# A decoder layer: Mamba block, attention over context, gated feed-forward

A Trainium2 kernel in raw Bass, and a series of changes to it. Each change is traced through the code, then its result is given.

The kernel runs one decoder layer as a series of phases, among them mamba_in, mamba_scan, kv_project, attention and feed_forward, each with one instruction stream per engine. Operands of the large products are split into a hi part and a lo remainder, and the tensor engine multiplies the parts with three_passes into PSUM. Many weight and activation tiles alternate between two slots s, so that loading, splitting and multiplying of neighbouring tiles overlap. Semaphore counts order every hand-over between engines. Some counts are raised once at the start so that a wait on tile n stands for an earlier use of the same slot.

## The inputs

The reference program's inputs, by name, type and shape:

~~~text
x: float32 [2, 512, 1024]
ctx_4096: float32 [2, 1024, 1024]
L0_attn_in_proj_w: float32 [1024, 4096]
L0_attn_conv_w: float32 [2048, 4]
L0_attn_conv_b: float32 [2048]
L0_attn_x_proj_w: float32 [96, 2048]
L0_attn_dt_proj_w: float32 [2048, 64]
L0_attn_dt_bias: float32 [2048]
L0_attn_A_log: float32 [2048, 16]
L0_attn_D_param: float32 [2048]
L0_attn_out_proj_w: float32 [1024, 2048]
L0_attn_dt_ln_w: float32 [64]
L0_attn_B_ln_w: float32 [16]
L0_attn_C_ln_w: float32 [16]
L0_xattn_Wq: float32 [1536, 1024]
L0_xattn_Wk: float32 [384, 1024]
L0_xattn_Wv: float32 [384, 1024]
L0_xattn_Wo: float32 [1024, 1536]
L0_ffn_w1: float32 [3584, 1024]
L0_ffn_w1_scale: float32 [28, 8]
L0_ffn_w3: float32 [3584, 1024]
L0_ffn_w3_scale: float32 [28, 8]
L0_ffn_w2: float32 [1024, 3584]
L0_ffn_w2_scale: float32 [8, 28]
~~~

## The kernel

This version passes the check below. Parts that the changes do not touch are left out, as marked.

~~~python
from contextlib import ExitStack
import numpy as np
import concourse.bass as bass
from concourse import mybir
F32 = mybir.dt.float32
F32R = mybir.dt.float32r
ALU = mybir.AluOpType
ACT = mybir.ActivationFunctionType
AX_X = mybir.AxisListType.X
P = 128
B, L, H = 2, 512, 1024
TOK = B * L
HT = H // P
DIN, NS, R, KC = 2048, 16, 64, 4
IT = DIN // P
E = R + 2 * NS
CTX = 1024
NH, KV, HD = 16, 4, 96
G = NH // KV
S = CTX + L
ST = S // P
QT = L // P
FF = 3584
FT = FF // P
CF = 4
FC = FT // CF
RMS_EPS, LN_EPS = 1e-6, 1e-5
BASE = 16640
TOP = 229344
class Phase:
    def __init__(self, nc):
        self.nc, self.banks, self.sems = nc, ExitStack(), []
    def bank(self, name, shape):
        return self.banks.enter_context(self.nc.psum_tensor(name, shape, F32))
    def sem(self, name):
        self.sems.append(self.nc.alloc_semaphore(name))
        return self.sems[-1]
    def release(self):
        for s in self.sems:
            self.nc.sync.sem_clear(s)
            self.nc.release_semaphore(s)
# ... lines 42 to 54 left out
def f32(ap):
    return ap.bitcast(F32)
# ... lines 57 to 60 left out
def mamba_in(nc, res, d, xc, ssm_n):
    sb = Arena(nc, "in")
    def sem(n):
        return res.sem("in_" + n)
# ... lines 65 to 72 left out
    pre = [sb(f"pre{s}", [P, B, L]) for s in range(2)]
    xpw = sb("xpw", [P, IT, E])
    xpw_hi = [sb(f"xpw_hi{s}", [P, E], F32R) for s in range(2)]
    xpw_lo = [sb(f"xpw_lo{s}", [P, E], F32R) for s in range(2)]
    cw = sb("cw", [P, IT, KC])
    cb = sb("cb", [P, IT])
# ... lines 79 to 96 left out
    w_hi_done, w_lo_done = sem("w_hi_done"), sem("w_lo_done")
    init_done, zeroed = sem("init_done"), sem("zeroed")
    main_done, xz_done, conv_step = sem("main_done"), sem("xz_done"), sem("conv_step")
    xc_done, xc_hi_done, xc_lo_done = sem("xc_done"), sem("xc_hi_done"), sem("xc_lo_done")
    xpw_hi_done, xpw_done, xproj_done = sem("xpw_hi_done"), sem("xpw_done"), sem("xproj_done")
    ssm_done, sq_done, ms_done = sem("ssm_done"), sem("sq_done"), sem("ms_done")
    rms_done, rr_done, n_done = sem("rms_done"), sem("rr_done"), sem("n_done")
    XP_LAST = IT + 1
    xc4 = xc[:].rearrange("p (b i) l -> p b i l", b=B)
    with nc.Block() as block:
        @block.sync
        def _(sp):
            for s in range(2):
                sp.dma_start(w[s][:], d["w_x"][s]).then_inc(w_ld[s], 16)
                for k in range(4 * s, 4 * s + 4):
                    sp.dma_start(x[:, k], d["x_t"][k]).then_inc(x_ld[k], 16)
            sp.dma_start(cw[:], d["conv_w"]).then_inc(par_ld, 16)
            sp.dma_start(cb[:], d["conv_b"]).then_inc(par_ld, 16)
            sp.dma_start(xpw[:], d["x_proj"]).then_inc(par_ld, 16)
            sp.dma_start(meanw[:], d["mean_w"]).then_inc(par_ld, 16)
            sp.dma_start(lnw[0:R], d["dt_ln"]).then_inc(par_ld, 16)
            sp.dma_start(lnw[R:R + NS], d["b_ln"]).then_inc(par_ld, 16)
            sp.dma_start(lnw[R + NS:E], d["c_ln"]).then_inc(par_ld, 16)
            with sp.Fori(0, IT // 2) as j:
                for s in range(2):
                    sp.wait_ge(w_lo_done, 2 * j + s + 1)
                    sp.dma_start(w[s][:], d["w_x"][(2 * j + s + 2) % IT]).then_inc(w_ld[s], 16)
            sp.wait_ge(n_done, 1)
            sp.dma_start(d["bc"].rearrange("b r l -> r b l"),
                         ssm_n[R:E].rearrange("r (b l) -> r b l", b=B)).then_inc(bc_st, 16)
            sp.wait_ge(bc_st, 16)
            for s in range(2):
                sp.wait_ge(w_ld[s], 16 * (IT // 2 + 1))
        @block.scalar
        def _(act):
            def split_w(s, load, tile):
                act.wait_ge(w_ld[s], load)
                nc.scalar.activation(w_hi[s][:], w[s][:], ACT.Copy).then_inc(w_hi_done, 1)
            act.sem_inc(xz_done, 1)
            split_w(0, 16, 0)
            for k in range(HT):
                act.wait_ge(x_ld[k], 16)
                nc.scalar.activation(x_hi[:, k], x[:, k], ACT.Copy).then_inc(x_hi_done, 1)
            act.wait_ge(init_done, 3)
            with act.Fori(0, IT // 2) as j:
                for s in range(2):
                    m = 2 * j + s
                    act.wait_ge(main_done, m)
                    split_w(1 - s, 16 * (j + 1 + s), m + 1)
                    act.wait_ge(main_done, m + 1)
                    act.wait_ge(conv_step, 8 * j)
                    nc.scalar.activation(xz[s][:, :, KC - 1:], ps[s][:], ACT.Copy).then_inc(xz_done, 1)
                    act.wait_ge(conv_step, 4 * m + 4)
                    nc.scalar.activation(xc4[:, :, m, :], pre[s][:], ACT.Silu).then_inc(xc_done, 1)
                    act.wait_ge(zeroed, 5)
                    act.wait_ge(xproj_done, m)
                    act.wait_ge(xc_done, m + 1)
                    nc.scalar.activation(xc_hi[s][:], xc4[:, :, m, :], ACT.Copy).then_inc(xc_hi_done, 1)
            act.wait_ge(xproj_done, XP_LAST)
            nc.scalar.activation(ssm[:], ps_xp[:], ACT.Copy).then_inc(ssm_done, 1)
            nc.scalar.activation(sq[:], ps_xp[:], ACT.Square).then_inc(sq_done, 1)
            act.wait_ge(ms_done, 1)
            nc.scalar.activation(rms[:], ps_ms[:], ACT.Sqrt, bias=eps[:, 0:1]).then_inc(rms_done, 1)
        @block.vector
        def _(dve):
            def split_w(s, n):
                dve.wait_ge(w_hi_done, n)
                nc.vector.tensor_tensor(w_lo[s][:], w[s][:], f32(w_hi[s][:]), ALU.subtract).then_inc(w_lo_done, 1)
            for s in range(2):
                nc.vector.memset(xz[s][:, :, 0:KC - 1], 0.0).then_inc(init_done, 1)
            nc.vector.memset(eps[:], RMS_EPS).then_inc(init_done, 1)
            nc.vector.memset(zero[:].bitcast(F32), 0.0).then_inc(zeroed, 1)
            nc.vector.memset(xpw_hi[1][:].bitcast(F32), 0.0).then_inc(zeroed, 1)
            nc.vector.memset(xpw_lo[1][:].bitcast(F32), 0.0).then_inc(zeroed, 1)
            nc.vector.memset(xc_hi[1][:].bitcast(F32), 0.0).then_inc(zeroed, 1)
            nc.vector.memset(xc_lo[1][:].bitcast(F32), 0.0).then_inc(zeroed, 1)
            split_w(0, 1)
            for k in range(HT):
                dve.wait_ge(x_hi_done, k + 1)
                nc.vector.tensor_tensor(x_lo[:, k], x[:, k], f32(x_hi[:, k]), ALU.subtract).then_inc(x_lo_done, 1)
            dve.wait_ge(par_ld, 16 * 7)
            with dve.Fori(0, IT // 2) as j:
                for s in range(2):
                    m = 2 * j + s
                    dve.wait_ge(main_done, m)
                    split_w(1 - s, m + 2)
                    dve.wait_ge(xpw_hi_done, m + 1)
                    nc.vector.tensor_tensor(xpw_lo[s][:], xpw[:, m, :], f32(xpw_hi[s][:]),
                                            ALU.subtract).then_inc(xpw_done, 1)
                    dve.wait_ge(xz_done, m + 2)
                    dve.wait_ge(xc_done, 2 * j)
                    nc.vector.tensor_scalar(acc[s][:], xz[s][:, :, 0:L], cw[:, m, 0:1], cb[:, bass.ds(m, 1)],
                                            ALU.mult, ALU.add).then_inc(conv_step, 1)
                    for t in range(1, KC):
                        a, o = (acc, pre) if t % 2 else (pre, acc)
                        dve.wait_ge(conv_step, 4 * m + t)
                        nc.vector.scalar_tensor_tensor(o[s][:], xz[s][:, :, t:t + L], cw[:, m, t:t + 1], a[s][:],
                                                       ALU.mult, ALU.add).then_inc(conv_step, 1)
                    dve.wait_ge(xc_hi_done, m + 1)
                    nc.vector.tensor_tensor(xc_lo[s][:], xc4[:, :, m, :], f32(xc_hi[s][:]),
                                            ALU.subtract).then_inc(xc_lo_done, 1)
            dve.wait_ge(rms_done, 1)
            nc.vector.reciprocal(sq[:], rms[:]).then_inc(rr_done, 1)
            dve.wait_ge(rr_done, 1)
            nc.vector.scalar_tensor_tensor(ssm_n[:], ssm[:].rearrange("e b l -> e (b l)"), lnw[:, 0:1],
                                           sq[:].rearrange("e b l -> e (b l)"),
                                           ALU.mult, ALU.mult).then_inc(n_done, 1)
        @block.gpsimd
        def _(pool):
            pool.wait_ge(par_ld, 16 * 7)
            pool.wait_ge(zeroed, 5)
            with pool.Fori(0, IT // 2) as j:
                for s in range(2):
                    m = 2 * j + s
                    pool.wait_ge(xproj_done, m)
                    nc.gpsimd.tensor_copy(xpw_hi[s][:], xpw[:, m, :]).then_inc(xpw_hi_done, 1)
        @block.tensor
        def _(pe):
            def main(m, s):
                pe.wait_ge(w_lo_done, m + 1)
                pe.wait_ge(xz_done, m)
                for k in range(HT):
                    pe.wait_ge(x_lo_done, k + 1)
                    for b in range(B):
                        c = slice(b * L, (b + 1) * L)
                        last = three_passes(nc, ps[s][:, b], w_hi[s][:, k], w_lo[s][:, k], x_hi[:, k, c], x_lo[:, k, c],
                                            k == 0, k == HT - 1)
                last.then_inc(main_done, 1)
            def xproj(s, ready, stop=False):
                pe.wait_ge(xc_lo_done, ready)
                pe.wait_ge(xpw_done, ready)
                for b in range(B):
                    last = three_passes(nc, ps_xp[:, b], xpw_hi[s][:], xpw_lo[s][:], xc_hi[s][:, b], xc_lo[s][:, b],
                                        False, stop)
                last.then_inc(xproj_done, 1)
            pe.wait_ge(zeroed, 5)
            pe.wait_ge(x_lo_done, 1)
            for b in range(B):
                nc.tensor.matmul(ps_xp[:, b], zero[:, 0:E], x_hi[:, 0, 0:L], start=True, stop=False)
            with pe.Fori(0, IT // 2) as j:
                for s in range(2):
                    main(2 * j + s, s)
                    xproj(1 - s, 2 * j + s)
            xproj(1, IT, stop=True)
            pe.wait_ge(sq_done, 1)
            pe.wait_ge(par_ld, 16 * 7)
            for b in range(B):
                last = nc.tensor.matmul(ps_ms[:, b], meanw[:], sq[:, b], start=True, stop=True)
            last.then_inc(ms_done, 1)
def mamba_scan(nc, res, d, xc, ssm_n):
# ... lines 247 to 249 left out
    NIT = B * IT
    NK = NS // 2
    CH = 4
# ... lines 253 to 290 left out
    with nc.Block() as block:
        @block.sync
        def _(sp):
            sp.dma_start(a_exp[:, 0:IT, :], d["a_log"]).then_inc(par_ld, 16)
            sp.dma_start(a_exp[:, IT:NIT, :], d["a_log"]).then_inc(par_ld, 16)
            for b in range(B):
                sp.dma_start(dt_b[:, b * IT:(b + 1) * IT], d["dt_bias"]).then_inc(par_ld, 16)
                sp.dma_start(d_p[:, b * IT:(b + 1) * IT], d["d_param"]).then_inc(par_ld, 16)
            sp.dma_start(ident[:], d["ident"]).then_inc(par_ld, 16)
            def load_w(it, s):
                sp.wait_ge(z_mm, 2 * (it // 2))
                i = it % IT
                sp.dma_start(dtw[s][:], d["dt_w"][i]).then_inc(wz_ld[s], 16)
                sp.dma_start(wz[s][:], d["w_z"][i]).then_inc(wz_ld[s], 16)
            with sp.Fori(0, B) as b:
                sp.wait_ge(z_mm, IT * b)
                sp.dma_start(xb[:], d["x_tb"][b]).then_inc(x_ld, 16)
                for s in range(2):
                    load_w(IT * b + s, s)
                for c in range(NS // CH):
                    sp.wait_ge(dbx_ready, b * (NK * (IT - 1) + (c + 1) * CH // 2))
                    sp.wait_ge(g_ready, b * (NK * (IT - 1) + (c + 1) * CH // 2))
                    n = c * CH
                    sp.dma_start(b_bc[:, n:n + CH], d["bc"][b, n:n + CH].partition_broadcast(P)).then_inc(bc_ld[c], 16)
                    sp.dma_start(c_bc[:, n:n + CH],
                                 d["bc"][b, NS + n:NS + n + CH].partition_broadcast(P)).then_inc(bc_ld[c], 16)
                with sp.Fori(1, IT // 2) as j:
                    for s in range(2):
                        load_w(IT * b + 2 * j + s, s)
            load_w(NIT, 0)
# ... lines 321 to 364 left out
        def _(dve):
# ... lines 366 to 418 left out
            after(NIT, 0)
        @block.gpsimd
        def _(pool):
            def before(it):
                pool.wait_ge(dd_done, it + 1)
                nc.gpsimd.tensor_tensor(dd[:], ee[:], dd[:], ALU.subtract).then_inc(cc_done, 1)
                pool.wait_ge(l_done, it + 1)
                pool.wait_ge(rl_done, it + 1)
                nc.gpsimd.tensor_tensor(ll[:], ll[:], rl[:], ALU.add).then_inc(lr_done, 1)
            before(0)
            with pool.Fori(0, NIT // 2) as j:
                for s in range(2):
                    it = 2 * j + s
                    pool.wait_ge(u_done, it + 1)
                    for k in range(NK):
                        if k % 2 == 0:
                            pool.wait_ge(bc_ld[k // 2], 32 * (it // IT + 1))
                        pool.wait_ge(pair_free, NK * it + k + 1)
                        nc.gpsimd.tensor_tensor(dbx[k % 2][:], u[s][:].unsqueeze(1).to_broadcast([P, 2, L]),
                                                b_bc[:, 2 * k:2 * k + 2], ALU.mult).then_inc(dbx_ready, 1)
                        if k == 5:
                            before(it + 1)
# ... lines 441 to 476 left out
class Norm:
# ... lines 478 to 491 left out
    def setup(self):
        self.nc.vector.memset(self.mean_w[:], 1.0 / H).then_inc(self.set, 1)
        self.nc.vector.memset(self.eps[:], LN_EPS).then_inc(self.set, 1)
# ... lines 495 to 507 left out
    def scalar(self, act):
        for m in range(HT):
            act.wait_ge(self.c_done, m + 1)
            if m >= 2:
                act.wait_ge(self.var_mm, m - 1)
            self.nc.scalar.activation(self.sq[m % 2][:], self.tile(m), ACT.Square).then_inc(self.sq_done, 1)
        act.wait_ge(self.var_mm, HT)
        act.wait_ge(self.set, 2)
        self.nc.scalar.activation(self.std[:], self.ps_var[:], ACT.Sqrt, bias=self.eps[:, 0:1]).then_inc(self.std_done, 1)
    def vector(self, dve):
        dve.wait_ge(self.mean_done, 1)
        for m in range(HT):
            self.nc.vector.tensor_tensor(self.tile(m), self.tile(m), self.ps_mean[:], ALU.subtract).then_inc(self.c_done, 1)
# ... lines 521 to 525 left out
        for m in range(HT):
            self.nc.vector.tensor_tensor(self.tile(m), self.tile(m), self.rstd[:], ALU.mult).then_inc(self.out_done, 1)
# ... lines 528 to 534 left out
    def tile(self, m):
        return self.v[:, m].rearrange("p (b l) -> p b l", b=B)
def project_add_norm(nc, res, phase, kt, act_src, w_dram, resid, out):
# ... lines 538 to 540 left out
    KH = kt // 2
    NT = 2 * HT
# ... lines 543 to 558 left out
    with nc.Block() as block:
        @block.sync
        def _(sp):
            for s in range(2):
                sp.dma_start(w[s][:], w_dram[s]).then_inc(w_ld[s], 16)
            with sp.Fori(0, kt // 2) as j:
                for s in range(2):
                    sp.wait_ge(a_lo_done, 2 * j)
                    sp.dma_start(a[s][:], act_src(2 * j + s)).then_inc(a_ld[s], 16)
            for m in range(HT):
                sp.dma_start(v[:, m], resid[m]).then_inc(v_ld, 16)
            with sp.Fori(0, HT - 1) as m:
                for s in range(2):
                    sp.wait_ge(w_lo_done, 2 * m + s + 1)
                    sp.dma_start(w[s][:], w_dram[2 * m + s + 2]).then_inc(w_ld[s], 16)
            ln.sync(sp, v, out)
        @block.scalar
        def _(act):
            def split_w(s, load):
                act.wait_ge(w_ld[s], load)
                nc.scalar.activation(w_hi[s][:], w[s][:], ACT.Copy).then_inc(w_hi_done, 1)
            split_w(0, 16)
            split_w(1, 16)
            with act.Fori(0, kt // 2) as j:
                for s in range(2):
                    act.wait_ge(a_ld[s], 16 * j + 16)
                    nc.scalar.activation(a_hi[:, 2 * j + s].rearrange("p (b l) -> p b l", b=B), a[s][:],
                                         ACT.Copy).then_inc(a_hi_done, 1)
            with act.Fori(0, HT - 1) as m:
                for s in range(2):
                    act.wait_ge(w_used, 2 * m + s + 1)
                    split_w(s, 16 * m + 32)
            ln.scalar(act)
        @block.vector
        def _(dve):
            def split_w(s, n):
                dve.wait_ge(w_hi_done, n)
                nc.vector.tensor_tensor(w_lo[s][:], w[s][:], f32(w_hi[s][:]), ALU.subtract).then_inc(w_lo_done, 1)
            def add(m):
                dve.wait_ge(w_used, 2 * m + 2)
                nc.vector.tensor_tensor(ln.tile(m), ln.tile(m), ps[:, m % 2], ALU.add).then_inc(v_done, 1)
            ln.setup()
            split_w(0, 1)
            split_w(1, 2)
            with dve.Fori(0, kt // 2) as j:
                for s in range(2):
                    dve.wait_ge(a_hi_done, 2 * j + s + 1)
                    nc.vector.tensor_tensor(a_lo[:, 2 * j + s].rearrange("p (b l) -> p b l", b=B), a[s][:],
                                            f32(a_hi[:, 2 * j + s]).rearrange("p (b l) -> p b l", b=B),
                                            ALU.subtract).then_inc(a_lo_done, 1)
            dve.wait_ge(v_ld, 16 * HT)
            with dve.Fori(0, HT - 1) as m:
                for s in range(2):
                    dve.wait_ge(w_used, 2 * m + s + 1)
                    split_w(s, 2 * m + s + 3)
                add(m)
            add(HT - 1)
            dve.wait_ge(v_done, HT)
            ln.vector(dve)
        @block.tensor
        def _(pe):
            def main(m, bank):
                for s in range(2):
                    pe.wait_ge(w_lo_done, 2 * m + s + 1)
                    for k in range(KH):
                        kk = s * KH + k
                        pe.wait_ge(a_lo_done, kk + 1)
                        for b in range(B):
                            c = slice(b * L, (b + 1) * L)
                            last = three_passes(nc, ps[:, bank, b], w_hi[s][:, k], w_lo[s][:, k],
                                                a_hi[:, kk, c], a_lo[:, kk, c], kk == 0, kk == kt - 1)
                    last.then_inc(w_used, 1)
            def mean(m, start=False, stop=False):
                pe.wait_ge(v_done, m + 1)
                ln.mean(v, m, start, stop)
            pe.wait_ge(ln.set, 2)
            main(0, 0)
            main(1, 1)
            mean(0, start=True)
            with pe.Fori(0, HT // 2 - 1) as j:
                for s in range(2):
                    main(2 * j + s + 2, s)
                    mean(2 * j + s + 1)
            mean(HT - 1, stop=True)
            ln.tensor(pe)
def kv_project(nc, res, d):
# ... lines 645 to 647 left out
    KW = KV * HD
    NCH = B * S // L
    CC = CTX // L
# ... lines 651 to 664 left out
    h_hi_done, h_lo_done = sem("h_hi_done"), sem("h_lo_done")
    k_mm, v_mm, kb_done, vb_done = sem("k_mm"), sem("v_mm"), sem("kb_done"), sem("vb_done")
    x1 = d["x1"].rearrange("k p (b l) -> b p k l", b=B)
    NB4 = L // P
    def chunks(eng, body):
        with eng.Fori(0, B) as b:
            for c in range(CC):
                body(CC * b + c, c, b, c * L)
        for b in range(B):
            body(CC * B + b, b, b, CTX)
    with nc.Block() as block:
        @block.sync
        def _(sp):
            sp.dma_start(wraw[0][:], d["w_k"]).then_inc(w_ld[0], 16)
            sp.dma_start(h[0][:], d["ctx"][0]).then_inc(h_ld[0], 16)
            sp.dma_start(wraw[1][:], d["w_v"]).then_inc(w_ld[1], 16)
            sp.dma_start(h[1][:], d["ctx"][1]).then_inc(h_ld[1], 16)
            for q in range(2, NCH):
                sp.wait_ge(h_lo_done, q - 1)
                src = d["ctx"][q] if q < B * CC else x1[q - B * CC]
                sp.dma_start(h[q % 2][:], src).then_inc(h_ld[q % 2], 16)
        @block.scalar
        def _(act):
            def split(q, s):
                act.wait_ge(h_ld[s], 16 * (q // 2) + 16)
                act.wait_ge(v_mm, NB4 * q)
                nc.scalar.activation(h_hi[s][:], h[s][:], ACT.Copy).then_inc(h_hi_done, 1)
            def body(q, s, b, t0):
                split(q, s)
                for i in range(KV):
                    n = KV * q + i
                    act.wait_ge(k_mm, n + 1)
                    act.wait_ge(k_st[i % 2], 16 * (2 * q + i // 2))
                    nc.scalar.activation(kb[i % 2][:], ps_k[:, i % 2], ACT.Copy).then_inc(kb_done, 1)
                    act.wait_ge(kb_done, n + 1)
                    act.dma_start(d["k"][KV * b + i][:, t0:t0 + L], kb[i % 2][:]).then_inc(k_st[i % 2], 16)
                for i in range(NB4):
                    n = NB4 * q + i
                    act.wait_ge(v_mm, NB4 + n + 1)
                    act.wait_ge(v_st[i % 2], 16 * (2 * q + i // 2))
                    nc.scalar.activation(vb[i % 2][:], ps_v[:, i % 2, 0:KW], ACT.Copy).then_inc(vb_done, 1)
                    act.wait_ge(vb_done, n + 1)
                    act.dma_start(d["v"][b, :, :, t0 // P + i].rearrange("g p d -> p g d"),
                                  vb[i % 2][:].rearrange("p (g d) -> p g d", g=KV)).then_inc(v_st[i % 2], 16)
            for hi, s in ((wk_hi, 0), (wv_hi, 1)):
                act.wait_ge(w_ld[s], 16)
                nc.scalar.activation(hi[:], wraw[s][:], ACT.Copy).then_inc(w_hi_done, 1)
            chunks(act, body)
            for s in range(2):
                act.wait_ge(k_st[s], 16 * NCH * KV // 2)
                act.wait_ge(v_st[s], 16 * NCH * NB4 // 2)
        @block.vector
        def _(dve):
            def body(q, s, b, t0):
                dve.wait_ge(h_hi_done, q + 1)
                nc.vector.tensor_tensor(h_lo[s][:], h[s][:], f32(h_hi[s][:]), ALU.subtract).then_inc(h_lo_done, 1)
            for n, (hi, lo) in enumerate(((wk_hi, wk_lo), (wv_hi, wv_lo))):
                dve.wait_ge(w_hi_done, n + 1)
                nc.vector.tensor_tensor(lo[:], wraw[n][:], f32(hi[:]), ALU.subtract).then_inc(w_lo_done, 1)
            chunks(dve, body)
        @block.tensor
        def _(pe):
            def body(q, s, b, t0):
                pe.wait_ge(h_lo_done, q + 1)
                pe.wait_ge(w_lo_done, 2)
                for i in range(KV):
                    if i < 2:
                        pe.wait_ge(kb_done, KV * q)
                    else:
                        pe.wait_ge(kb_done, KV * q + i - 1)
                    c = slice(i * HD, (i + 1) * HD)
                    for k in range(HT):
                        last = three_passes(nc, ps_k[:, i % 2], wk_hi[:, k, c], wk_lo[:, k, c],
                                            h_hi[s][:, k], h_lo[s][:, k], k == 0, k == HT - 1)
                    last.then_inc(k_mm, 1)
                for i in range(NB4):
                    if i < 2:
                        pe.wait_ge(vb_done, NB4 * q)
                    else:
                        pe.wait_ge(vb_done, NB4 * q + i - 1)
                    c = slice(i * P, (i + 1) * P)
                    for k in range(HT):
                        last = three_passes(nc, ps_v[:, i % 2, 0:KW], h_hi[s][:, k, c], h_lo[s][:, k, c],
                                            wv_hi[:, k], wv_lo[:, k], k == 0, k == HT - 1)
                    last.then_inc(v_mm, 1)
            pe.sem_inc(v_mm, NB4)
            chunks(pe, body)
def attention(nc, res, d):
# ... lines 753 to 755 left out
    NHD = B * NH
    NW = B * KV
    SCALE = 1.0 / float(HD) ** 0.5
    NSL = 4
    LAG = 3
# ... lines 761 to 783 left out
    NB = S // L
# ... lines 785 to 806 left out
    with nc.Block() as block:
        @block.sync
        def _(sp):
            def load_kv(w):
                sp.dma_start(k[:], d["k"][w]).then_inc(kv_ld, 16)
                sp.dma_start(v[:], d["v"].rearrange("b g p t d -> (b g) p t d")[w]).then_inc(kv_ld, 16)
            def body(hd, w, g, s):
                if g == 0:
                    sp.wait_ge(kv_lo_done, 2 * w + 2)
                    load_kv((w + 1) % NW)
                sp.wait_ge(wq_lo_done, hd + 1)
                sp.dma_start(wq[g % 2][:], d["w_q"][(hd + 2) % NH]).then_inc(wq_ld[g % 2], 16)
            sp.dma_start(wq[0][:], d["w_q"][0]).then_inc(wq_ld[0], 16)
            sp.dma_start(wq[1][:], d["w_q"][1]).then_inc(wq_ld[1], 16)
            for m in range(HT):
                if m >= 2:
                    sp.wait_ge(x_lo_done, m - 1)
                sp.dma_start(x[m % 2][:], d["x1"][m]).then_inc(x_ld[m % 2], 16)
                if m == 1:
                    load_kv(0)
                    sp.dma_start(ident[:], d["ident"]).then_inc(id_ld, 16)
            heads(sp, body)
            for s in range(2):
                sp.wait_ge(wq_ld[s], 16 * (NHD // 2 + 1))
            sp.wait_ge(kv_ld, 32 * (NW + 1))
        @block.scalar
        def _(act):
# ... lines 834 to 851 left out
            def body(hd, w, g, s):
# ... lines 853 to 856 left out
                for t in range(ST):
# ... lines 858 to 868 left out
                    if t == 9:
                        store(hd, e)
            act.sem_inc(exp_done, 2)
            act.wait_ge(set_done, 6)
            split_wq(0, 16)
# ... lines 874 to 887 left out
        def _(dve):
            def split_wq(s, n):
                dve.wait_ge(wq_hi_done, n)
                nc.vector.tensor_tensor(wq_lo[s][:], wq[s][:], f32(wq_hi[s][:]), ALU.subtract).then_inc(wq_lo_done, 1)
            def split_kv(w, s):
                dve.wait_ge(kv_hi_done, 2 * w + 2)
                nc.vector.tensor_tensor(k_lo[s][:], k[:], f32(k_hi[s][0:HD]), ALU.subtract).then_inc(kv_lo_done, 1)
                nc.vector.tensor_tensor(v_lo[s][:, :, 0:HD], v[:], f32(v_hi[s][:, :, 0:HD]),
                                        ALU.subtract).then_inc(kv_lo_done, 1)
            def queries(hd, s):
                dve.wait_ge(q_hi_done, hd + 1)
                nc.vector.tensor_tensor(q_lo[s][:], ps_q[:], f32(q_hi[s][0:HD]), ALU.subtract).then_inc(q_lo_done, 1)
            def maximum(hd, i):
                dve.wait_ge(mx_mm, QT * hd + i + 1)
# ... lines 902 to 912 left out
            def body(hd, w, g, s):
                e = g % 2
                divide1(hd)
                for t in range(ST):
                    n = ST * hd + t
                    dve.wait_ge(exp_done, n + 3)
                    dve.wait_ge(pv_mm, ST * hd + t + 1)
                    nc.vector.tensor_copy(p_hi[t % NSL][:], p[t % NSL][:]).then_inc(p_hi_done, 1)
                    if t == 1:
                        queries(hd + 1, 1 - e)
                    if t == 2:
                        divide2(hd, e)
                    if t == 3:
                        split_wq(e, hd + 3)
                    if t == 5 and g == 1:
                        split_kv(w + 1, 1 - s)
                    if t in (4, 6, 8, 10):
                        maximum(hd + 1, t // 2 - 2)
# ... lines 931 to 938 left out
            for m in range(HT):
                dve.wait_ge(x_hi_done, m + 1)
                nc.vector.tensor_tensor(x_lo[:, m], x[m % 2][:], f32(x_hi[:, m]), ALU.subtract).then_inc(x_lo_done, 1)
                if m == 1:
                    split_kv(0, 0)
# ... lines 944 to 950 left out
            divide2(NHD, 0)
        @block.gpsimd
        def _(pool):
            def body(hd, w, g, s):
                for t in range(ST):
                    pool.wait_ge(p_hi_done, ST * hd + t + 1)
                    pool.wait_ge(pv_mm, ST * hd + t + 1)
                    nc.gpsimd.tensor_tensor(p_lo[t % NSL][:], p[t % NSL][:], f32(p_hi[t % NSL][:]),
                                            ALU.subtract).then_inc(p_lo_done, 1)
            pool.sem_inc(p_lo_done, NSL)
            heads(pool, body)
        @block.tensor
        def _(pe):
# ... lines 964 to 994 left out
            def body(hd, w, g, s):
# ... lines 996 to 1018 left out
                for t in range(ST - LAG, ST):
                    values(hd, t, s)
            pe.sem_inc(pv_mm, NSL)
            pe.wait_ge(id_ld, 16)
            pe.wait_ge(set_done, 9)
# ... lines 1024 to 1031 left out
def feed_forward(nc, res, d, out):
    sb = Arena(nc, "ff")
    def sem(n):
        return res.sem("ff_" + n)
# ... lines 1036 to 1046 left out
    scales = [sb(f"scale{n}", [P, FT * HT]) for n in range(3)]
    ln = Norm(nc, res, sb, "ff", sq=[sg, hf])
    ln.over(y)
    ps_g, ps_u = res.bank("ff_ps_g", [P, B, L]), res.bank("ff_ps_u", [P, B, L])
# ... lines 1051 to 1056 left out
    w2s_done, w2_hi_done, w2_lo_done = sem("w2s_done"), sem("w2_hi_done"), sem("w2_lo_done")
    g_mm, u_mm, y_mm = sem("g_mm"), sem("u_mm"), sem("y_mm")
    sg_done, hf_done, h_hi_done, h_lo_done, y_done = (sem("sg_done"), sem("hf_done"), sem("h_hi_done"),
                                                      sem("h_lo_done"), sem("y_done"))
    with nc.Block() as block:
        @block.sync
        def _(sp):
            def load_w(f, e):
                for i, name in enumerate(("w_1", "w_3")):
                    sp.dma_start(w[2 * i + e][:], d[name][f % FT]).then_inc(w_ld[2 * i + e], 16)
            for m in range(HT):
                sp.dma_start(y[:, m], d["x2"][m]).then_inc(y_ld, 16)
                if m == 0:
                    load_w(0, 0)
                    for n, name in enumerate(("s_1", "s_3", "s_2")):
                        sp.dma_start(scales[n][:], d[name].partition_broadcast(P)).then_inc(sc_ld, 16)
            load_w(1, 1)
            for s in range(2):
                sp.dma_start(w2[s][:], d["w_2"][s]).then_inc(w2_ld[s], 16)
            with sp.Fori(0, FC) as c:
                for f in range(CF):
                    sp.wait_ge(w_lo_done, 2 * (CF * c + f) + 2)
                    load_w(CF * c + f + 2, f % 2)
                with sp.Fori(0, HT // 2) as j:
                    for s in range(2):
                        sp.wait_ge(w2_lo_done, HT * c + 2 * j + s + 1)
                        sp.dma_start(w2[s][:], d["w_2"][(HT * c + 2 * j + s + 2) % (FC * HT)]).then_inc(w2_ld[s], 16)
            for s in range(4):
                sp.wait_ge(w_ld[s], 16 * (FT // 2 + 1))
            for s in range(2):
                sp.wait_ge(w2_ld[s], 16 * (FC * HT // 2 + 1))
            ln.sync(sp, y, out)
        @block.scalar
        def _(act):
            def split_w(f, e):
                for i in range(2):
                    n = 2 * f + i
                    act.wait_ge(ws_done, n + 1)
                    act.wait_ge((g_mm, u_mm)[i], f)
                    nc.scalar.activation(w_hi[2 * i + e][:], w[2 * i + e][:], ACT.Copy).then_inc(w_hi_done, 1)
            def split_w2(n, s):
                act.wait_ge(w2s_done, n + 1)
                act.wait_ge(y_mm, n)
                nc.scalar.activation(w2_hi[s][:], w2[s][:], ACT.Copy).then_inc(w2_hi_done, 1)
            act.wait_ge(ws_done, 1)
            nc.scalar.activation(w_hi[0][:], w[0][:], ACT.Copy).then_inc(w_hi_done, 1)
            act.wait_ge(y_ld, 16 * HT)
            for m in range(HT):
                nc.scalar.activation(x_hi[:, m], y[:, m], ACT.Copy).then_inc(x_hi_done, 1)
            act.wait_ge(ws_done, 2)
            nc.scalar.activation(w_hi[2][:], w[2][:], ACT.Copy).then_inc(w_hi_done, 1)
            with act.Fori(0, FC) as c:
                for f in range(CF):
                    ff = CF * c + f
                    if f < CF - 1:
                        split_w(ff + 1, 1 - f % 2)
                    else:
                        for s in range(2):
                            split_w2(HT * c + s, s)
                    act.wait_ge(g_mm, ff + 2)
                    act.wait_ge(hf_done, ff)
                    nc.scalar.activation(sg[:], ps_g[:], ACT.Silu).then_inc(sg_done, 1)
                    act.wait_ge(hf_done, ff + 1)
                    act.wait_ge(y_mm, HT * c + 1)
                    nc.scalar.activation(h_hi[:, f], hf[:], ACT.Copy).then_inc(h_hi_done, 1)
                with act.Fori(0, HT // 2 - 1) as j:
                    for s in range(2):
                        split_w2(HT * c + 2 * j + s + 2, s)
                split_w(CF * c + CF, 0)
            ln.scalar(act)
        @block.vector
        def _(dve):
            def scale_w(f, e):
                for i in range(2):
                    slot = 2 * i + e
                    dve.wait_ge(w_ld[slot], 16 * (f // 2 + 1))
                    sc = scales[i][:, bass.ds((f % FT) * HT, HT)].unsqueeze(2).to_broadcast([P, HT, P])
                    nc.vector.tensor_tensor(w[slot][:], w[slot][:], sc, ALU.mult).then_inc(ws_done, 1)
            def rest_w(f, e):
                for i in range(2):
                    slot = 2 * i + e
                    dve.wait_ge(w_hi_done, 2 * f + i + 1)
                    nc.vector.tensor_tensor(w_lo[slot][:], w[slot][:], f32(w_hi[slot][:]),
                                            ALU.subtract).then_inc(w_lo_done, 1)
            def scale_w2(n, s):
                dve.wait_ge(w2_ld[s], 16 * (n // 2 + 1))
                sc = scales[2][:, bass.ds(n * CF, CF)].unsqueeze(2).to_broadcast([P, CF, P])
                nc.vector.tensor_tensor(w2[s][:], w2[s][:], sc, ALU.mult).then_inc(w2s_done, 1)
            def rest_w2(n, s):
                dve.wait_ge(w2_hi_done, n + 1)
                nc.vector.tensor_tensor(w2_lo[s][:], w2[s][:], f32(w2_hi[s][:]), ALU.subtract).then_inc(w2_lo_done, 1)
            def add_y(c, m, s):
                dve.wait_ge(y_mm, HT * c + m + 2)
                nc.vector.tensor_tensor(ln.tile(m), ln.tile(m), ps_y[s][:], ALU.add).then_inc(y_done, 1)
            ln.setup()
            dve.sem_inc(y_done, 1)
            dve.wait_ge(sc_ld, 48)
            scale_w(0, 0)
            for m in range(HT):
                dve.wait_ge(x_hi_done, m + 1)
                nc.vector.tensor_tensor(x_lo[:, m], y[:, m], f32(x_hi[:, m]), ALU.subtract).then_inc(x_lo_done, 1)
            rest_w(0, 0)
            with dve.Fori(0, FC) as c:
                for f in range(CF):
                    ff = CF * c + f
                    if f < CF - 1:
                        scale_w(ff + 1, 1 - f % 2)
                        rest_w(ff + 1, 1 - f % 2)
                    else:
                        for s in range(2):
                            scale_w2(HT * c + s, s)
                            rest_w2(HT * c + s, s)
                    dve.wait_ge(sg_done, ff + 1)
                    dve.wait_ge(u_mm, ff + 2)
                    dve.wait_ge(h_lo_done, ff)
                    nc.vector.tensor_tensor(hf[:], sg[:], ps_u[:], ALU.mult).then_inc(hf_done, 1)
                    dve.wait_ge(h_hi_done, ff + 1)
                    nc.vector.tensor_tensor(h_lo[:, f], hf[:], f32(h_hi[:, f]), ALU.subtract).then_inc(h_lo_done, 1)
                with dve.Fori(0, HT // 2 - 1) as j:
                    for s in range(2):
                        n = HT * c + 2 * j + s
                        scale_w2(n + 2, s)
                        add_y(c, 2 * j + s, s)
                        rest_w2(n + 2, s)
                scale_w(CF * c + CF, 0)
                rest_w(CF * c + CF, 0)
                for s in range(2):
                    add_y(c, HT - 2 + s, s)
            dve.wait_ge(y_done, FC * HT + 1)
            ln.vector(dve)
        @block.tensor
        def _(pe):
            def product(ps, slot):
                for k in range(HT):
                    pe.wait_ge(x_lo_done, k + 1)
                    for b in range(B):
                        t = slice(b * L, (b + 1) * L)
                        last = three_passes(nc, ps[:, b], w_hi[slot][:, k], w_lo[slot][:, k], x_hi[:, k, t],
                                            x_lo[:, k, t], k == 0, k == HT - 1)
                return last
            def down(c, m, s):
                n = HT * c + m
                pe.wait_ge(w2_lo_done, n + 1)
                pe.wait_ge(y_done, n)
                for k in range(CF):
                    pe.wait_ge(h_lo_done, CF * c + k + 1)
                    for b in range(B):
                        last = three_passes(nc, ps_y[s][:, b], w2_hi[s][:, k], w2_lo[s][:, k], h_hi[:, k, b],
                                            h_lo[:, k, b], k == 0, k == CF - 1)
                last.then_inc(y_mm, 1)
            for free in (g_mm, u_mm, y_mm):
                pe.sem_inc(free, 1)
            with pe.Fori(0, FC) as c:
                for f in range(CF):
                    ff = CF * c + f
                    pe.wait_ge(w_lo_done, 2 * ff + 1)
                    pe.wait_ge(sg_done, ff)
                    product(ps_g, f % 2).then_inc(g_mm, 1)
                    pe.wait_ge(w_lo_done, 2 * ff + 2)
                    pe.wait_ge(hf_done, ff)
                    product(ps_u, 2 + f % 2).then_inc(u_mm, 1)
                with pe.Fori(0, HT // 2) as j:
                    for s in range(2):
                        down(c, 2 * j + s, s)
            pe.wait_ge(ln.set, 2)
            pe.wait_ge(y_done, FC * HT + 1)
            for m in range(HT):
                ln.mean(y, m, m == 0, m == HT - 1)
            ln.tensor(pe)
def decoder_layer(nc, d):
    for name, shape in (("bc", [B, 2 * NS, L]), ("y", [B * IT + 1, P, L]), ("x1", [HT, P, TOK]), ("x2", [HT, P, TOK]),
                        ("k", [B * KV, HD, S]), ("v", [B, KV, P, ST, HD]), ("attn", [B * NH + 1, HD, L])):
        d[name] = nc.dram_tensor(name, shape, F32, kind="Internal").ap()
# ... lines 1230 to 1244 left out
def kernel(**inputs):
# ... lines 1246 to 1289 left out
    d = {n[3:]: nc.dram_tensor(n, v.shape, F32, kind="ExternalInput").ap() for n, v in arrays.items()}
    d["out"] = nc.dram_tensor("out", (HT, P, TOK), F32, kind="ExternalOutput").ap()
# ... lines 1292 to 1295 left out
~~~

## The check

Each version is built for the chip and then run in the instruction-level simulator with its race detector on. The run must end, and the outputs must be finite and agree with the reference within bounds. A version can fail by a data race (a PSUM bank conflict among them), a semaphore race, a deadlock, NaN or inf, wrong values, a read of memory that it has not written, or a refusal by the build. The simulator fills memory that was never written with NaN and refuses most reads of bytes that still belong to an earlier tile.

## Change 1, to the kernel above

~~~diff
--- before.py
+++ after.py
@@ -1096,7 +1096,7 @@
                     nc.scalar.activation(w_hi[2 * i + e][:], w[2 * i + e][:], ACT.Copy).then_inc(w_hi_done, 1)
             def split_w2(n, s):
                 act.wait_ge(w2s_done, n + 1)
-                act.wait_ge(y_mm, n)
+                act.wait_ge(y_mm, 2 * (n // 2))
                 nc.scalar.activation(w2_hi[s][:], w2[s][:], ACT.Copy).then_inc(w2_hi_done, 1)
             act.wait_ge(ws_done, 1)
             nc.scalar.activation(w_hi[0][:], w[0][:], ACT.Copy).then_inc(w_hi_done, 1)
@@ -1113,11 +1113,11 @@
                     else:
                         for s in range(2):
                             split_w2(HT * c + s, s)
-                    act.wait_ge(g_mm, ff + 2)
+                    act.wait_ge(g_mm, ff + 1)
                     act.wait_ge(hf_done, ff)
                     nc.scalar.activation(sg[:], ps_g[:], ACT.Silu).then_inc(sg_done, 1)
                     act.wait_ge(hf_done, ff + 1)
-                    act.wait_ge(y_mm, HT * c + 1)
+                    act.wait_ge(y_mm, HT * c)
                     nc.scalar.activation(h_hi[:, f], hf[:], ACT.Copy).then_inc(h_hi_done, 1)
                 with act.Fori(0, HT // 2 - 1) as j:
                     for s in range(2):
~~~

In feed_forward, three waits on the scalar engine become lower: split_w2 waits for y_mm at 2 * (n // 2), the Silu into sg waits for g_mm at ff + 1, and the copy into h_hi waits for y_mm at HT * c. Two things are to be checked: whether down has finished reading w2_hi[s] before split_w2 rewrites it, and whether ps_g holds tile ff's finished product when Silu reads it.

`for free in (g_mm, u_mm, y_mm):` with `pe.sem_inc(free, 1)` starts each count at 1, so `y_mm` reads n + 2 once down n has finished. For n = 3 the new wait in `split_w2` asks for 2, which down 0 supplies, while the last reader of `w2_hi[1]` is down 1. `act.wait_ge(w2s_done, n + 1)` does not cover it, because on the vector engine `scale_w2(n + 2, s)` stands before the `add_y` that waits for down 1. That is one fault, in the inner loop.

The Silu of ff = 0 comes before that loop. `product(ps_g, f % 2).then_inc(g_mm, 1)` brings `g_mm` to 2 when tile 0 is complete, but `act.wait_ge(g_mm, ff + 1)` asks for 1, a value present before any matmul. `act.wait_ge(hf_done, ff)` asks for 0, and `split_w(1, 1)` asks `g_mm` and `u_mm` for 1.

Nothing therefore keeps the scalar engine from reading `ps_g` while the tensor engine writes it. The Trainium skill's PSUM page makes such an access to one bank and quadrant a collision with wrong data.

Verdict: it fails with a data race.

Result: the version failed with a data race.

~~~text
PsumBankConflict: PSUM bank conflict (core 0): Activation READ(ff_ps_g) and the earlier PE WRITE(ff_ps_g) both use PSUM bank 4, partitions 0-31, and nothing orders them: the earlier instruction is PE instruction #7918 and engine Activation is only synchronized with PE instructions through #7898. Two engines may not access one 2048-byte PSUM bank within the same 32-partition quadrant at the same time, reads included and whether or not their bytes overlap (here partitions 0-127 on PE and 0-127 on Activation): the bank is one single-ported RAM per partition and the hardware does not arbitrate. On trn2 the NEFF runs to completion and NRT reports TRAINIUM_NC_ERROR_TYPE_PSUM_COLLISION (NRT_EXEC_COMPLETED_WITH_ERR, code 1004), a colliding read can return corrupted data and a colliding Activation or DVE write is mostly dropped; measured for every pairing of a PE write, an Activation read or write and a DVE read or write in one block, clean across quadrants and across banks. Order the two with a semaphore wait, or put them on different banks. (neuron-cc's scheduler fences such pairs, in a pass concourse does not run; Tile serializes the accesses to each PSUM bank.)
[cut]
~~~

## Change 2, to the kernel above

~~~diff
--- before.py
+++ after.py
@@ -132,7 +132,6 @@
             def split_w(s, load, tile):
                 act.wait_ge(w_ld[s], load)
                 nc.scalar.activation(w_hi[s][:], w[s][:], ACT.Copy).then_inc(w_hi_done, 1)
-            act.sem_inc(xz_done, 1)
             split_w(0, 16, 0)
             for k in range(HT):
                 act.wait_ge(x_ld[k], 16)
@@ -148,9 +147,8 @@
                     nc.scalar.activation(xz[s][:, :, KC - 1:], ps[s][:], ACT.Copy).then_inc(xz_done, 1)
                     act.wait_ge(conv_step, 4 * m + 4)
                     nc.scalar.activation(xc4[:, :, m, :], pre[s][:], ACT.Silu).then_inc(xc_done, 1)
-                    act.wait_ge(zeroed, 5)
+                    act.wait_ge(xc_done, m + 1)
                     act.wait_ge(xproj_done, m)
-                    act.wait_ge(xc_done, m + 1)
                     nc.scalar.activation(xc_hi[s][:], xc4[:, :, m, :], ACT.Copy).then_inc(xc_hi_done, 1)
             act.wait_ge(xproj_done, XP_LAST)
             nc.scalar.activation(ssm[:], ps_xp[:], ACT.Copy).then_inc(ssm_done, 1)
@@ -180,10 +178,7 @@
                     m = 2 * j + s
                     dve.wait_ge(main_done, m)
                     split_w(1 - s, m + 2)
-                    dve.wait_ge(xpw_hi_done, m + 1)
-                    nc.vector.tensor_tensor(xpw_lo[s][:], xpw[:, m, :], f32(xpw_hi[s][:]),
-                                            ALU.subtract).then_inc(xpw_done, 1)
-                    dve.wait_ge(xz_done, m + 2)
+                    dve.wait_ge(xz_done, m + 1)
                     dve.wait_ge(xc_done, 2 * j)
                     nc.vector.tensor_scalar(acc[s][:], xz[s][:, :, 0:L], cw[:, m, 0:1], cb[:, bass.ds(m, 1)],
                                             ALU.mult, ALU.add).then_inc(conv_step, 1)
@@ -204,17 +199,19 @@
         @block.gpsimd
         def _(pool):
             pool.wait_ge(par_ld, 16 * 7)
-            pool.wait_ge(zeroed, 5)
             with pool.Fori(0, IT // 2) as j:
                 for s in range(2):
                     m = 2 * j + s
                     pool.wait_ge(xproj_done, m)
                     nc.gpsimd.tensor_copy(xpw_hi[s][:], xpw[:, m, :]).then_inc(xpw_hi_done, 1)
+                    pool.wait_ge(xpw_hi_done, m + 1)
+                    nc.gpsimd.tensor_tensor(xpw_lo[s][:], xpw[:, m, :], f32(xpw_hi[s][:]),
+                                            ALU.subtract).then_inc(xpw_done, 1)
         @block.tensor
         def _(pe):
             def main(m, s):
                 pe.wait_ge(w_lo_done, m + 1)
-                pe.wait_ge(xz_done, m)
+                pe.wait_ge(xz_done, 2 * (m // 2))
                 for k in range(HT):
                     pe.wait_ge(x_lo_done, k + 1)
                     for b in range(B):
@@ -687,7 +684,7 @@
         def _(act):
             def split(q, s):
                 act.wait_ge(h_ld[s], 16 * (q // 2) + 16)
-                act.wait_ge(v_mm, NB4 * q)
+                act.wait_ge(v_mm, NB4 * 2 * (q // 2))
                 nc.scalar.activation(h_hi[s][:], h[s][:], ACT.Copy).then_inc(h_hi_done, 1)
             def body(q, s, b, t0):
                 split(q, s)
~~~

The change drops the initial xz_done increment and adjusts its waits, moves the xpw_lo subtraction to GpSimd, removes two zeroed waits, and rounds down kv_project's v_mm wait in split. Two things are to be checked: whether the memsets of xpw_hi[1], xpw_lo[1] and xc_hi[1] precede every later write there, and whether h_hi[s] is rewritten only after the matmuls of chunk q - 2 have read it.

The memsets bring `zeroed` to 5, and the tensor engine passes `pe.wait_ge(zeroed, 5)` before `xproj(1, 0)` reads the zeroed slot 1 and raises `xproj_done` to 1. The next writers of slot 1 work on m = 1: GpSimd for `xpw_hi[1]` and `xpw_lo[1]`, the scalar engine for `xc_hi[1]`. Both first wait for `xproj_done` at 1. Matmuls finish in program order by the Trainium skill's TensorE page, so that count follows every read, and the memsets precede the reads.

In kv_project `v_mm` starts at NB4 = 4 and gains 4 per chunk. For q = 3 the new wait asks for 8, while chunk 1 ends at 12. The scalar engine has by then left body 2, whose last turn, n = 11, waits `act.wait_ge(v_mm, NB4 + n + 1)`, 16, the end of chunk 2. Every body ends with such a wait, so `h_hi[s]` is free.

`xz_done` now counts copies alone. The vector engine's m + 1 means copy m, and 2 * (m // 2) is never below m - 1, so tile m - 2 has left `ps[s]`. GpSimd raises `xpw_done` once per tile.

Verdict: it passes the check.

Result: the version passed the check.

## Change 3, to the kernel above

~~~diff
--- before.py
+++ after.py
@@ -148,9 +148,8 @@
                     nc.scalar.activation(xz[s][:, :, KC - 1:], ps[s][:], ACT.Copy).then_inc(xz_done, 1)
                     act.wait_ge(conv_step, 4 * m + 4)
                     nc.scalar.activation(xc4[:, :, m, :], pre[s][:], ACT.Silu).then_inc(xc_done, 1)
-                    act.wait_ge(zeroed, 5)
+                    act.wait_ge(xc_done, m + 1)
                     act.wait_ge(xproj_done, m)
-                    act.wait_ge(xc_done, m + 1)
                     nc.scalar.activation(xc_hi[s][:], xc4[:, :, m, :], ACT.Copy).then_inc(xc_hi_done, 1)
             act.wait_ge(xproj_done, XP_LAST)
             nc.scalar.activation(ssm[:], ps_xp[:], ACT.Copy).then_inc(ssm_done, 1)
@@ -180,9 +179,6 @@
                     m = 2 * j + s
                     dve.wait_ge(main_done, m)
                     split_w(1 - s, m + 2)
-                    dve.wait_ge(xpw_hi_done, m + 1)
-                    nc.vector.tensor_tensor(xpw_lo[s][:], xpw[:, m, :], f32(xpw_hi[s][:]),
-                                            ALU.subtract).then_inc(xpw_done, 1)
                     dve.wait_ge(xz_done, m + 2)
                     dve.wait_ge(xc_done, 2 * j)
                     nc.vector.tensor_scalar(acc[s][:], xz[s][:, :, 0:L], cw[:, m, 0:1], cb[:, bass.ds(m, 1)],
@@ -204,12 +200,14 @@
         @block.gpsimd
         def _(pool):
             pool.wait_ge(par_ld, 16 * 7)
-            pool.wait_ge(zeroed, 5)
             with pool.Fori(0, IT // 2) as j:
                 for s in range(2):
                     m = 2 * j + s
                     pool.wait_ge(xproj_done, m)
                     nc.gpsimd.tensor_copy(xpw_hi[s][:], xpw[:, m, :]).then_inc(xpw_hi_done, 1)
+                    pool.wait_ge(xpw_hi_done, m + 1)
+                    nc.gpsimd.tensor_tensor(xpw_lo[s][:], xpw[:, m, :], f32(xpw_hi[s][:]),
+                                            ALU.subtract).then_inc(xpw_done, 1)
         @block.tensor
         def _(pe):
             def main(m, s):
~~~

In mamba_in, the subtraction that writes xpw_lo moves from the vector engine to GpSimd, and the waits on zeroed are removed from the scalar engine and GpSimd. Two things are to be checked: whether the memsets of xpw_hi[1], xpw_lo[1] and xc_hi[1] precede every later write to those buffers, and whether xproj has finished reading xpw_lo[s] before GpSimd rewrites it.

Of the xpw and xc buffers the memsets zero slot 1 alone, and `xproj(1, 0)` is its first reader, behind `pe.wait_ge(zeroed, 5)`. Its last matmul raises `xproj_done` to 1. GpSimd writes slot 1 first at m = 1, after `pool.wait_ge(xproj_done, m)`, and the scalar engine writes `xc_hi[1]` after `act.wait_ge(xproj_done, m)`, both at 1. The chain memset, `zeroed`, `xproj(1, 0)`, `xproj_done` thus stands in front of all three writes, and the removed waits added nothing to it.

A call of xproj with ready = r reads the slot of tile r - 1 and leaves `xproj_done` at r + 1. A count of m therefore covers tile m - 2, the previous user of slot s. The Trainium skill's TensorE page has matmuls complete in program order, so one increment on the last covers the call. Both GpSimd writes of the turn follow that wait.

`pool.wait_ge(xpw_hi_done, m + 1)` makes the subtraction wait for the copy it reads. `xpw_done` still rises once per tile, 16 times, and `xproj(1, IT, stop=True)` asks for 16.

Verdict: it passes the check.

Result: the version passed the check.

## Change 4, on top of change 3

~~~diff
--- before.py
+++ after.py
@@ -179,6 +179,9 @@
                     m = 2 * j + s
                     dve.wait_ge(main_done, m)
                     split_w(1 - s, m + 2)
+                    dve.wait_ge(xpw_hi_done, m + 1)
+                    nc.vector.tensor_tensor(xpw_lo[s][:], xpw[:, m, :], f32(xpw_hi[s][:]),
+                                            ALU.subtract).then_inc(xpw_done, 1)
                     dve.wait_ge(xz_done, m + 2)
                     dve.wait_ge(xc_done, 2 * j)
                     nc.vector.tensor_scalar(acc[s][:], xz[s][:, :, 0:L], cw[:, m, 0:1], cb[:, bass.ds(m, 1)],
~~~

In mamba_in, the vector engine again waits on xpw_hi_done and subtracts into xpw_lo[s], incrementing xpw_done, while GpSimd keeps its own subtraction into that buffer. Two things are to be checked: whether the writes to xpw_lo[s] by the two engines are ordered against each other and against xproj's reads, and whether each value of xpw_done that xproj waits for stands for a finished tile.

In turn m GpSimd waits for `xproj_done` at m, copies into `xpw_hi[s]`, raises `xpw_hi_done` to m + 1, waits for that value and writes `xpw_lo[s]`. The vector engine's returned line waits for the same m + 1 and writes `xpw_lo[s]` as well. Against the reads of tile m - 2 both writes are ordered, since the copy stands behind `xproj_done` in GpSimd's turn. Against each other they are not: the increment of the copy releases both, and neither engine waits for anything the other's subtraction raises. At m = 0 two engines thus write `xpw_lo[0]` with no order, in the turn before that of its first reader, `xproj(0, 1)`.

Each subtraction raises `xpw_done`, so tile 0 alone brings 2, and 16 tiles bring 32. xproj asks for 1 when it takes tile 0, so the vector engine's increment meets that wait while GpSimd can still be writing under the matmuls. It asks for 2 for tile 1, which tile 0 already supplies.

Both engines form the same difference, but the detector judges order, and the two writes of `xpw_lo[0]` are a data race.

Verdict: it fails with a data race.

Result: the version failed with a data race.

~~~text
RaceCondition: Single-core race (core 0)
WRITE(in_xpw_lo0_69) without proper synchronization with prior op WRITE(in_xpw_lo0_69) which is Pool instruction #7, but this WRITE is only synchronized with Pool instructions through #5.
Prior Instruction I-409 :  PL TensorTensor wait:S[in_xpw_hi_done]>=R[Pool_tmp_406] out=[dt.float32r@in_xpw_lo0_69_set:[[96, 128], [1, 96]]] in=[dt.float32@in_xpw_66_set:R[Pool_tmp_404][[1536, 128], [1, 96]], dt.float32@in_xpw_hi0_67_set:[[96, 128], [1, 96]]] op=AluOpType.subtract  update:S[in_xpw_done]++1
Current Instruction I-276 : DVE TensorTensor out=[dt.float32r@in_xpw_lo0_69_set:[[96, 128], [1, 96]]] in=[dt.float32@in_xpw_66_set:R[DVE_tmp_281][[1536, 128], [1, 96]], dt.float32@in_xpw_hi0_67_set:[[96, 128], [1, 96]]] op=AluOpType.subtract  update:S[in_xpw_done]++1
~~~
